# A change to a kernel

A Trainium2 kernel in raw Bass. Each change is traced through the code before it is run; then its result is given, and at the end why.

## The inputs

From the reference program:

~~~python
kernel_name = 'mk_gnn_preln_d4_gnn_r16_18b6f2'
~~~

The reference program's inputs, by name, type and shape:

~~~text
x: float32 [3125, 128]
src: int32 [100000]
dst: int32 [100000]
edge_attr_16: float32 [100000, 16]
edge_type_8: int32 [100000]
edge_weight: float32 [100000]
L0_gnn_W: float32 [128, 128]
L0_gnn_att_src: float32 [8, 16]
L0_gnn_att_dst: float32 [8, 16]
L0_gnn_bias: float32 [128]
L0_gnn_gamma: float32 [128]
L0_gnn_beta: float32 [128]
L1_gnn_comp1: float32 [8, 8]
L1_gnn_V1: float32 [8, 128, 128]
L1_gnn_bias1: float32 [128]
L1_gnn_comp2: float32 [8, 8]
L1_gnn_V2: float32 [8, 128, 128]
L1_gnn_bias2: float32 [128]
L2_gnn_Wq: float32 [128, 512]
L2_gnn_bq: float32 [512]
L2_gnn_Wk: float32 [128, 512]
L2_gnn_bk: float32 [512]
L2_gnn_Wv: float32 [128, 512]
L2_gnn_bv: float32 [512]
L2_gnn_Wskip: float32 [128, 128]
L2_gnn_bskip: float32 [128]
L2_gnn_Wbeta: float32 [384]
L2_gnn_gn_weight: float32 [128]
L2_gnn_gn_bias: float32 [128]
L2_gnn_gn_mean_scale: float32 [128]
L3_gnn_ee_w1: float32 [16, 128]
L3_gnn_ee_b1: float32 [128]
L3_gnn_ee_g1: float32 [128]
L3_gnn_ee_bb1: float32 [128]
L3_gnn_ee_w2: float32 [128, 128]
L3_gnn_ee_b2: float32 [128]
L3_gnn_mlp_w1: float32 [128, 128]
L3_gnn_mlp_b1: float32 [128]
L3_gnn_mlp_g1: float32 [128]
L3_gnn_mlp_bb1: float32 [128]
L3_gnn_mlp_w2: float32 [128, 128]
L3_gnn_mlp_b2: float32 [128]
L3_gnn_mlp_g2: float32 [128]
L3_gnn_mlp_bb2: float32 [128]
~~~

## The kernel

This version passes the check below. Parts that the changes do not touch are left out, as marked.

~~~python
from contextlib import ExitStack
import concourse.bass as bass
from concourse import mybir
F32 = mybir.dt.float32
I32 = mybir.dt.int32
ALU = mybir.AluOpType
ACT = mybir.ActivationFunctionType
AX_X = mybir.AxisListType.X
P = 128
N = 3125
E = 100000
D = 128
NT = -(-N // P)
NLAST = N - (NT - 1) * P
NP = NT * P
# ... lines 16 to 18 left out
K = 2 * SS
# ... lines 20 to 26 left out
R_REL = 8
TW = 32
NB = 2 * ST
TN = -(-N // TW)
TN4 = 4 * NT
PC, PB = 8, 110
PR = PC * PB
# ... lines 34 to 36 left out
NW = NT * D
ARENA = 30720
def build(nc, t, out):
    ctx = ExitStack()
    with ctx:
# ... lines 42 to 44 left out
        def sem(name):
            stage_sems.append(nc.alloc_semaphore(name=name))
            return stage_sems[-1]
        def end_stage():
            nc.clear_and_free_semaphores(stage_sems)
            stage_sems.clear()
            nc.all_engine_barrier()
        def dram(name, shape, dt=F32):
            return nc.dram_tensor(name, shape, dt, kind="Internal").ap()
        X = sb("X", [P, NW])
        H = sb("H", [P, NW])
        HT = sb("HT", [P, NP])
# ... lines 57 to 59 left out
        idx_pair, npair = idx_a[:, 0:PR], idx_b[0:1, 0:PR]
# ... lines 61 to 68 left out
        att = sb("att", [P, K * 8])
        ident = sb("ident", [P, P])
# ... lines 71 to 75 left out
        A = sb("arena", [P, ARENA])
        PS = ctx.enter_context(nc.psum_tensor("PS", [P, 4096], F32))
# ... lines 78 to 83 left out
        tab_rel = dram("tab_rel", [NP * R_REL, D])
        tab_x = dram("tab_x", [NP, D])
        tab_h = dram("tab_h", [NP, D])
        tab_u = dram("tab_u", [TN4, P, P])
        c_rows = dram("c_rows", [4, NP])
        a_rows = dram("a_rows", [TN4, P])
        pair_key = dram("pair_key", [1, NB])
        pair_n = dram("pair_n", [PC, PB], I32)
# ... lines 92 to 94 left out
        edge_sum = dram("edge_sum", [P, NW])
        rel_w = dram("rel_w", [2, P, R_REL * D])
        EW = small[0:17, 0:D]
# ... lines 98 to 102 left out
        def v3(ap, n=D):
            return ap.rearrange("p (t f) -> p t f", f=n)
        def bc_in(ap, n):
            return ap.unsqueeze(len(ap.shape)).to_broadcast(list(ap.shape) + [n])
        def bc_mid(ap, n):
            return ap.unsqueeze(1).to_broadcast([ap.shape[0], n, ap.shape[1]])
# ... lines 109 to 120 left out
        class Chain:
            def __init__(self, name, eng):
                self.sem, self.n, self.eng = sem(name), 0, eng
            def __call__(self, ins):
                self.n += 1
                ins.then_inc(self.sem, 1)
                self.eng.wait_ge(self.sem, self.n)
        def node_view(dram_ap, full):
            if full:
# ... lines 130 to 136 stand in the diff
            mu, var, std = A[:, N0:N0 + NT], A[:, N0 + 32:N0 + 32 + NT], A[:, N0 + 64:N0 + 64 + NT]
            sq, es = A[:, N0 + 128:N0 + 128 + NW], A[:, N0 + 128 + NW:N0 + 128 + 2 * NW]
            with nc.Block() as block:
                if table:
                    @block.sync
                    def _(sp):
                        sp.dma_start(es, edge_sum).then_inc(s_e, 16)
                        sp.dma_start(idx_last, t["src_t"]).then_inc(s_ix, 16)
                        rows = tab_h.rearrange("(t p) f -> p t f", p=P)
                        for g, (a, b) in enumerate(GROUPS):
                            sp.wait_ge(s_h, g + 1)
                            sp.dma_start(rows[:, a:b, :], v3(H[:, a * D:b * D])).then_inc(s_o, 16)
                        sp.wait_ge(s_o, 112)
                        sp.wait_ge(s_ix, 16)
                if then:
                    @block.sync
                    def _(sp):
# ... lines 154 to 163 stand in the diff
                        dve.tensor_tensor(v3(H[:, a * D:b * D]), v3(X[:, a * D:b * D]), bc_in(mu[:, a:b], D),
                                          ALU.subtract).then_inc(s_cen, 1)
                    for g, (a, b) in enumerate(GROUPS):
                        dve.wait_ge(s_sq, g + 1)
                        ins = dve.tensor_reduce(var[:, a:b], v3(sq[:, a * D:b * D]), AX_X, ALU.add)
# ... lines 169 to 174 left out
                    for a, b in GROUPS:
                        ins = dve.scalar_tensor_tensor(v3(H[:, a * D:b * D]), v3(H[:, a * D:b * D]), 0.0,
                                                       bc_in(std[:, a:b], D), ALU.max, ALU.mult)
                        if table:
                            ch(ins)
                            ins = dve.tensor_tensor(H[:, a * D:b * D], H[:, a * D:b * D], es[:, a * D:b * D], ALU.add)
                        ins.then_inc(s_h, 1)
                    if then:
# ... lines 183 to 195 stand in the diff
                            nc.scalar.copy(HT[:, a * P:b * P], PS[:, a * P:b * P]).then_inc(s_te, 1)
                    if then:
                        then.scalar(act)
# ... lines 199 to 212 stand in the diff
        def project_tiles(pe, srcT, w, s_out, s_in=None):
            for g in range(7):
                if s_in is not None:
                    pe.wait_ge(s_in, g + 1)
# ... lines 217 to 219 left out
                ins.then_inc(s_out, 1)
        def node_sum(pe, src, dst, s_in, s_out):
            for g, (first, last) in enumerate(GROUPS):
                pe.wait_ge(s_in, g + 1)
# ... lines 224 to 226 left out
            ins.then_inc(s_out, 1)
        def stage_begin():
            s_x, s_row, s_zero = sem("s_x"), sem("s_row"), sem("s_zero")
# ... lines 230 to 240 left out
            jf, ej, nf, base, oob = (A[:, 2144 + 4 * i:2148 + 4 * i] for i in range(5))
# ... lines 242 to 245 left out
            s_cen, s_sq, s_var, s_std, s_h, s_t, s_te = (sem("n0" + x) for x in
                                                         ("_cen", "_sq", "_var", "_std", "_h", "_t", "_te"))
            s_w, s_mm, s_ev, s_st, s_tab, s_ad = (sem("g0_" + x) for x in ("w", "mm", "ev", "st", "tab", "ad"))
            o = 12288
            mu, lvar, std = A[:, o:o + NT], A[:, o + 32:o + 32 + NT], A[:, o + 64:o + 64 + NT]
            sq = A[:, o + 128:o + 128 + NW]
            o += 128 + NW
            tab = A[:, o:o + NT * 136].rearrange("p (t f) -> p t f", f=136)
# ... lines 254 to 259 left out
            with nc.Block() as block:
                @block.sync
                def _(sp):
# ... lines 263 to 265 left out
                    sp.dma_start(v3(X[:, 0:(NT - 1) * D]), node_view(t["x"], True)).then_inc(s_x, 16)
# ... lines 267 to 291 left out
                def _(pool):
# ... lines 293 to 299 left out
                    nc.gpsimd.affine_select(out=lastmask[:], in_=ones[:], compare_op=ALU.is_ge, fill=0.0,
                                            base=NLAST - 1, pattern=[[0, P]], channel_multiplier=-1).then_inc(s_const, 1)
# ... lines 302 to 327 left out
                def _(dve):
# ... lines 329 to 368 left out
                    for a, b in GROUPS:
                        dve.scalar_tensor_tensor(v3(H[:, a * D:b * D]), v3(H[:, a * D:b * D]), 0.0,
                                                 bc_in(std[:, a:b], D), ALU.max, ALU.mult).then_inc(s_h, 1)
# ... lines 372 to 379 left out
                    dve.wait_ge(s_w, 48)
# ... lines 381 to 394 left out
                def _(pe):
# ... lines 396 to 399 left out
                    pe.wait_ge(s_w, 48)
                    project_tiles(pe, HT, w, s_mm, s_te)
                    pe.wait_ge(s_slot, 1)
                    for i, src in enumerate((sl[0], sl[1], raw[2])):
                        for g in range(2):
                            pe.wait_ge(s_ev, min(2 * i + g + 1, 7))
                            for b in range(4):
                                o = (2 * i + g) * 512 + b * JB
                                ins = nc.tensor.transpose(PS[:, o:o + JB],
                                                          src[0:JB, b * SUPER + g * P:b * SUPER + (g + 1) * P],
# ... lines 410 to 417 stand in the diff
            G = A[:, o:o + RG * 1024]
            o += RG * 1024
            Y = [A[:, o + 8 * WY * i:o + 8 * WY * (i + 1)].rearrange("p (k f) -> p k f", f=WY) for i in range(2)]
            o += 16 * WY
            GE = A[:, o:o + NQ * 1024]
            assert o + NQ * 1024 <= 29000
            M, MW = ([att[:, 2048 * j + 1024 * i:2048 * j + 1024 * (i + 1)] for i in range(2)] for j in range(2))
            pos, need = HT[0:1, 0:SS].bitcast(I32), HT[0:1, SS:SS + SETS].bitcast(I32)
# ... lines 426 to 428 left out
            m_done, w_done, sum_done, add_done, z_done, r_done, s_ones, s_pos, s_ew = (
                sem("s2_" + x) for x in ("m", "w", "s", "a", "z", "r", "one", "pos", "ew"))
            with nc.Block() as block:
                @block.sync
                def _(sp):
# ... lines 434 to 439 stand in the diff
                        if s >= NQ:
                            sp.wait_ge(z_done, s - NQ + 1)
                        steps = load_tiles(mybir.EngineType.SP, estep, 4 * s, ST - 1)
                        for u, e in enumerate(steps):
# ... lines 444 to 447 left out
                    sp.wait_ge(s_ew, 48)
                @block.gpsimd
                def _(pool):
                    for g in range(GROUPS_N):
                        if g >= RG:
                            pool.wait_ge(sum_done, 4 * (g - RG + 7))
                        for c in range(8 * g, min(8 * g + 8, 2 * ST)):
                            o = (c % (8 * RG)) * D
                            pool.indirect_dma_start(
                                out=G[:, o:o + D], out_offset=None, in_=table,
# ... lines 458 to 461 left out
                                pool.sem_inc(landed, 1)
                    last = GROUPS_N - 1
                    pool.wait_ge(full[last % RG], 128 * (last // RG) + 16 * (2 * ST - 8 * last))
# ... lines 465 to 470 stand in the diff
                            act.wait_ge(sum_done, 4 * (s - 1))
                        for v in range(2):
                            b = 2048 + (s % 2) * 1024 + v * 512
# ... lines 474 to 482 left out
                def _(pe):
                    def features(s):
# ... lines 485 to 487 left out
                            pe.wait_ge(r_done, s - 1)
                        for k in range(8):
                            b = 2048 + (s % 2) * 1024 + k * P
# ... lines 491 to 496 stand in the diff
                        if s + 1 < SETS:
                            features(s + 1)
                        at = load_tiles(mybir.EngineType.PE, pos, s * 4, 4 * RG - 1)
# ... lines 500 to 503 left out
                        for u, e in enumerate(at):
# ... lines 505 to 517 left out
                def _(dve):
                    ch = Chain("s2_c", dve)
                    ch(dve.memset(GE[0:32, :], 1.0))
                    for y in Y:
                        ch(dve.memset(y[:, :, D:WY], 1.0))
                    dve.sem_inc(s_ones, 1)
# ... lines 524 to 529 stand in the diff
                        for k in range(8):
                            c = 8 * s + k
                            ins = dve.tensor_scalar(M[s % 2][:, k * P:(k + 1) * P], iota_row[:], drel[:, c:c + 1], None,
                                                    ALU.is_equal)
                        ins.then_inc(m_done, 1)
                    onehots(0)
# ... lines 536 to 541 stand in the diff
                            dve.wait_ge(sum_done, ss + 1)
                            for v, (lo, hi) in enumerate(((0, W // 2), (W // 2, W))):
                                if ss or v:
                                    dve.wait_ge(add_done, 2 * ss + v)
                                a = ACC[:, bass.ds(n * W + lo, hi - lo)]
                                dve.tensor_tensor(a, a, PS[:, u * 512 + lo:u * 512 + hi], ALU.add).then_inc(add_done, 1)
            return ACC
        def stage_gat(ad, aside):
            LAG, RG = 8, 12
            CH = SETS // 4
            RS, W = 4, 136
# ... lines 553 to 559 left out
            ACC = A[:, o + 6144:o + 6144 + NT * W]
# ... lines 561 to 663 left out
                def _(pool):
                    for s in range(SETS):
                        if s >= RG:
                            pool.wait_ge(y_done, s - RG + 1)
                        for k in range(7 if picked(s) else 8):
                            o = ((s % RG) * 8 + k) * 136
                            pool.indirect_dma_start(
                                out=G[:, o:o + 136], out_offset=None, in_=tab0,
                                in_offset=bass.IndirectOffsetOnAxis(ap=idx_src[:, 8 * s + k:8 * s + k + 1], axis=0)
                            ).then_inc(full[s % RG], 16)
# ... lines 674 to 1004 left out
                def _(sp):
                    sp.dma_start(v3(first), bias.unsqueeze(0).unsqueeze(0).to_broadcast([P, 4, D])).then_inc(s_first, 16)
                    aside.loads(sp)
                    aside.stores(sp)
                @block.scalar
                def _(act):
                    aside.scalar(act)
                    plan.scalar(act)
                @block.gpsimd
                def _(pool):
                    for g in range(GROUPS_N):
                        if g >= RG:
                            pool.wait_ge(sum_done, g - RG + 7)
                        for c in range(8 * g, min(8 * g + 8, 2 * ST)):
                            o = (c % (8 * RG)) * D
                            pool.indirect_dma_start(
                                out=G[:, o:o + D], out_offset=None, in_=table,
                                in_offset=bass.IndirectOffsetOnAxis(ap=idx_row[:, c:c + 1], axis=0)
                            ).then_inc(full[g % RG], 16)
# ... lines 1024 to 1090 left out
                def _(sp):
                    for q in range(QUADS):
                        if q >= 2:
                            sp.wait_ge(sel_act, NA * (q - 1))
                            sp.wait_ge(sel_dve, ND * (q - 1))
                        sp.dma_start(SRC[q % 2].rearrange("p (u e) -> p u e", u=4),
                                     last_src[q, :, 3, P:2 * P].unsqueeze(0).to_broadcast([P, 4, P])
                                     ).then_inc(s_src[q % 2], 16)
                @block.gpsimd
                def _(pool):
                    for g in range(GROUPS_N):
                        if g >= RG:
                            pool.wait_ge(sum_done, g - RG + 7)
                        for c in range(8 * g, 8 * g + gathers(g)):
                            o = (c % (8 * RG)) * D
                            pool.indirect_dma_start(
                                out=G[:, o:o + D], out_offset=None, in_=table,
                                in_offset=bass.IndirectOffsetOnAxis(ap=idx_last[:, c:c + 1], axis=0)
                            ).then_inc(full[g % RG], 16)
# ... lines 1110 to 1215 left out
        def bn_vector(dve, ch, Z, gamma, beta, v, mean_scale=None, by_group=None):
# ... lines 1217 to 1251 left out
        def stage_gat_end(ACC):
            s_w = sem("g1_w")
# ... lines 1254 to 1258 left out
            bias, gam, bet, mean, var, std = (A[:, o + D * i:o + D * (i + 1)] for i in range(6))
            with nc.Block() as block:
                @block.sync
                def _(sp):
                    bcast_load(sp, bias, t["L0_gnn_bias"]).then_inc(s_w, 16)
                    bcast_load(sp, gam, t["L0_gnn_gamma"]).then_inc(s_w, 16)
                    bcast_load(sp, bet, t["L0_gnn_beta"]).then_inc(s_w, 16)
                @block.vector
                def _(dve):
# ... lines 1268 to 1274 left out
                    dve.wait_ge(s_w, 48)
                    for a, b in GROUPS:
                        z = v3(Z[:, a * D:b * D])
                        dve.tensor_tensor(z, z, bc_mid(bias, b - a), ALU.add).then_inc(bn[0], 1)
                    ch(dve.tensor_tensor(X[:], X[:], H[:], ALU.add))
                    dve.wait_ge(bn[0], len(GROUPS))
# ... lines 1281 to 1283 left out
                def _(pe):
                    bn_tensor(pe, Z, SQ, bn)
                @block.scalar
                def _(act):
                    bn_scalar(act, Z, SQ, var, std, bn)
        class RelRows:
            def __init__(self):
                self.s_ix = sem("rr_ix")
                self.typ = att[:, 0:2 * ST].bitcast(I32)
# ... lines 1293 to 1295 left out
            def vector(self, dve):
                dve.wait_ge(self.s_ix, 32)
                dve.scalar_tensor_tensor(idx_row, idx_row, float(R_REL), self.typ, ALU.mult, ALU.add)
        class RelTable:
            def __init__(self, name, i, base, beside=None, ahead=None):
                self.i, self.beside, self.ahead = i, beside, ahead
                self.s_w, self.s_mm, self.s_ea, self.s_ev = (sem(name + x) for x in ("_w", "_mm", "_ea", "_ev"))
                self.s_out = [sem(f"{name}_o{j}") for j in range(4)]
                self.wr = A[:, base:base + 1024]
                self.tb = [A[:, base + 1024 * (j + 1):base + 1024 * (j + 2)] for j in range(4)]
            def sync(self, sp, s_h):
                tab3 = tab_rel.rearrange("(t p r) o -> t p (r o)", p=P, r=R_REL)
                sp.dma_start(self.wr, rel_w[self.i]).then_inc(self.s_w, 16)
                if self.ahead:
                    self.ahead.loads(sp)
                for a in range(NT):
                    sp.wait_ge(self.s_ea, a + 1)
                    sp.wait_ge(self.s_ev, a + 1)
                    sp.dma_start(tab3[a], self.tb[a % 4]).then_inc(self.s_out[a % 4], 16)
                    if a == NT - 4 and self.beside:
                        self.beside.stores(sp)
                for j in range(4):
# ... lines 1318 to 1327 stand in the diff
            def vector(self, dve):
                for a in range(NT):
                    if a == 8 and self.ahead:
                        self.ahead.vector(dve)
                    dve.wait_ge(self.s_mm, a + 1)
                    if a >= 4:
                        dve.wait_ge(self.s_out[a % 4], 16 * (a // 4))
                    b = (a % 4) * 1024
                    dve.tensor_copy(self.tb[a % 4][:, 0:512], PS[:, b:b + 512]).then_inc(self.s_ev, 1)
            def scalar(self, act):
                for a in range(NT):
                    act.wait_ge(self.s_mm, a + 1)
                    if a >= 4:
                        act.wait_ge(self.s_out[a % 4], 16 * (a // 4))
                    b = (a % 4) * 1024 + 512
                    nc.scalar.copy(self.tb[a % 4][:, 512:1024], PS[:, b:b + 512]).then_inc(self.s_ea, 1)
            def tensor(self, pe, s_te):
                pe.wait_ge(self.s_w, 16)
                for a in range(NT):
                    if a < 4:
                        pe.wait_ge(s_te, min(2 * a + 2, 7))
# ... lines 1349 to 1355 left out
                    ins.then_inc(self.s_mm, 1)
        def stage_rel_end(name, then):
            s_h, s_t, s_te = (sem(name + x) for x in ("_h", "_t", "_te"))
            with nc.Block() as block:
                @block.sync
                def _(sp):
                    then.sync(sp, s_h)
                @block.gpsimd
                def _(pool):
                    then.gpsimd(pool)
                @block.vector
                def _(dve):
                    for a, b in GROUPS:
                        dve.tensor_scalar(H[:, a * D:b * D], PS[:, a * D:b * D], 0.0, None, ALU.max).then_inc(s_h, 1)
                    then.vector(dve)
                @block.tensor
                def _(pe):
                    transpose_tiles(pe, H, s_h, s_t)
                    then.tensor(pe, s_te)
                @block.scalar
                def _(act):
                    for g in range(7):
                        a, b = 512 * g, min(512 * g + 512, NP)
# ... lines 1379 to 1483 stand in the diff
                    ins = nc.tensor.matmul(PS[:, o + h * P:o + (h + 1) * P], self.wq[:, h * P:(h + 1) * P],
                                           self.wk[:, h * 129:h * 129 + P], start=True, stop=True)
                ins.then_inc(self.s_b7, 1)
                pe.wait_ge(self.s_b7e, 1)
                for h in range(4):
                    nc.tensor.matmul(PS[:, o + 4 * h:o + 4 * h + 4], self.wq[:, h * P:(h + 1) * P], self.bk,
# ... lines 1490 to 1493 left out
                pe.wait_ge(self.s_pr, 1)
                nc.tensor.matmul(PS[0:4, o + 32:o + 36], self.prod, ones[:, 0:4], start=True, stop=True
                                 ).then_inc(self.s_b7, 1)
                pe.wait_ge(self.s_sr, 16)
                for half in range(2):
                    pe.wait_ge(self.s_b7e, 2 + half)
                    for u in range(4):
                        c = 4 * half + u
# ... lines 1502 to 1508 stand in the diff
                act.wait_ge(self.s_b7, 2)
                nc.scalar.activation(self.v, PS[:, o:o + 16:5], ACT.Copy, scale=scale)
                nc.scalar.activation(self.b, PS[:, o + 16:o + 32:5], ACT.Copy, scale=scale)
                nc.scalar.activation(self.beta, PS[0:4, o + 32:o + 33], ACT.Copy, scale=scale).then_inc(self.s_b7e, 1)
                for half in range(2):
# ... lines 1514 to 1521 stand in the diff
                    pe.wait_ge(s_te, g + 1)
                    for h in range(4):
                        i = 4 * g + h
                        if i < 7:
                            pe.wait_ge(s_te, i + 1)
                        else:
                            self.moved(pe, i - 7)
                        nc.tensor.matmul(PS[:, (i % 7) * 512:(i % 7) * 512 + n], self.m[:, h * P:(h + 1) * P], x,
                                         start=True, stop=True).then_inc(self.s_u, 1)
                    if g:
                        pe.wait_ge(self.s_ce, g)
                    nc.tensor.matmul(PS[0:4, 3584:3584 + n], self.v, x, start=True, stop=True).then_inc(self.s_c, 1)
# ... lines 1534 to 1538 left out
            def scalar(self, act):
                for g in range(7):
                    if g >= 4:
                        act.wait_ge(self.s_uo[g % 4], 16)
                    for h in (0, 2):
                        act.wait_ge(self.s_u, 4 * g + h + 1)
                        o, src = self.move(g, h)
                        nc.scalar.activation(o, src, ACT.Identity, bias=self.b[:, h:h + 1]).then_inc(self.s_ua, 1)
                    act.wait_ge(self.s_c, g + 1)
                    n = self.width(g)
# ... lines 1549 to 1555 stand in the diff
                    for h in (1, 3):
                        dve.wait_ge(self.s_u, 4 * g + h + 1)
                        o, src = self.move(g, h)
                        dve.tensor_scalar(o, src, self.b[:, h:h + 1], None, ALU.add).then_inc(self.s_uv, 1)
        def stage_attention():
            NG, RG, RU, W = PR // 4, 12, 6, 129
            ACC = A[:, 0:TN4 * W]
            o = TN4 * W
# ... lines 1564 to 1572 left out
            T = [A[:, o + 4 * W * i:o + 4 * W * (i + 1)].rearrange("p (u e) -> p u e", e=W) for i in range(2)]
# ... lines 1574 to 1594 left out
            with nc.Block() as block:
                @block.sync
                def _(sp):
                    sp.dma_start(nf, pair_nf.rearrange("c p -> (c p)").unsqueeze(0).to_broadcast([P, PR])
                                 ).then_inc(s_nf, 16)
                    sp.dma_start(ct.rearrange("t (h n) -> t h n", h=4),
                                 c_rows[:, 0:TN * TW].rearrange("h (t n) -> t h n", n=TW)).then_inc(s_ct, 16)
# ... lines 1602 to 1614 left out
                def _(pool):
                    for g in range(NG):
                        if g >= RG:
                            pool.wait_ge(sum_done, 2 * (g - RG + 1))
                        for u in range(4):
                            o = ((g % RG) * 4 + u) * W
                            pool.indirect_dma_start(
                                out=G[:, o:o + D], out_offset=None, in_=tab_x,
                                in_offset=bass.IndirectOffsetOnAxis(ap=idx_pair[:, 4 * g + u:4 * g + u + 1], axis=0)
                            ).then_inc(full[g % RG], 16)
# ... lines 1625 to 1681 left out
                def _(act):
# ... lines 1683 to 1698 left out
                    def weights(g):
# ... lines 1700 to 1702 left out
                        for u in range(4):
                            ins = nc.scalar.activation(PT[g % 2][:, u * P:(u + 1) * P], T[g % 2][:, u, 0:P], ACT.Exp,
                                                       bias=rr[g % 4][:, 2 * u + 1:2 * u + 2], scale=-1.0)
# ... lines 1706 to 1788 left out
        def stage_transformer_end(ACC):
            names = ("w", "zn", "zt", "ze", "at", "ae", "o", "oe", "ske", "tm", "gr", "pk", "sig", "gin", "gelu")
            s_w, s_zn, s_zt, s_ze, s_at, s_ae, s_o, s_oe, s_ske, s_tm, s_gr, s_pk, s_sig, s_gin, s_gelu = (
# ... lines 1792 to 1809 left out
            with nc.Block() as block:
# ... lines 1811 to 1874 left out
                def _(pool):
                    for c in range(NT):
                        pool.wait_ge(s_tm, 2 * c + 2)
                        sk = SK[:, c * D:(c + 1) * D]
                        nc.gpsimd.tensor_tensor(sk, sk, OUT[:, c * D:(c + 1) * D], ALU.subtract).then_inc(s_pk, 1)
                @block.vector
                def _(dve):
# ... lines 1882 to 1887 left out
                    def normalise(g):
                        lo, hi = GROUPS[g]
# ... lines 1890 to 1933 left out
        class PairPlan:
            def __init__(self):
                self.s_ld, self.s_key, self.s_kb, self.s_n, self.s_st = (
                    sem("pp_" + x) for x in ("ld", "key", "kb", "n", "st"))
                self.last = H[0:1, 800:800 + NB].bitcast(I32)
                self.key, self.step = H[0:1, 1600:1600 + NB], H[0:1, 2400:2400 + NB]
                self.one = HT[0:1, 4 * ST:4 * ST + NB]
                self.keyb, self.junk = H[0:PB, 0:NB], H[0:PB, 800:800 + NB]
                o = 2784
                self.jf, self.ej, self.nf, self.oob = (HT[0:PB, o + PC * i:o + PC * (i + 1)] for i in range(4))
                self.n_i = HT[0:PB, o + 4 * PC:o + 5 * PC].bitcast(I32)
# ... lines 1945 to 1981 left out
        class PairRows:
            def __init__(self):
                self.s_g, self.s_d, self.s_s, self.s_st = (sem("pr_" + x) for x in ("g", "d", "s", "st"))
                w = PC * P
                self.di, self.si = (A[0:PB, w * i:w * (i + 1)].bitcast(I32) for i in range(2))
                self.df, self.sf = (A[0:PB, w * i:w * (i + 1)] for i in (2, 3))
# ... lines 1988 to 2009 left out
        class RelationWeights:
            def __init__(self, base):
                self.s_wl, self.s_wr, self.s_ws = (sem("e_" + x) for x in ("wl", "wr", "ws"))
                self.v = [A[:, base + 2112 * i:base + 2112 * i + 1024] for i in range(2)]
                self.wr = [A[:, base + 2112 * i + 1024:base + 2112 * i + 2048] for i in range(2)]
                self.cb = [A[:, base + 2112 * i + 2048:base + 2112 * i + 2112] for i in range(2)]
                assert base + 4224 <= ARENA
# ... lines 2017 to 2026 left out
            def vector(self, dve):
                ch = Chain("e_relc", dve)
                def relation_weights(i, first, last):
                    dve.wait_ge(self.s_wl, 64)
                    for b in range(first, last):
                        for r in range(R_REL):
                            o, src = self.wr[i][:, r * D:(r + 1) * D], self.v[i][:, b * D:(b + 1) * D]
# ... lines 2034 to 2044 left out
        class EdgeStatistics:
            def __init__(self):
# ... lines 2047 to 2072 left out
            def scalar(self, act):
                act.wait_ge(self.s_var, 1)
                nc.scalar.activation(self.std, self.var, ACT.Sqrt).then_inc(self.s_std, 1)
# ... lines 2076 to 2100 left out
            def vector(self, dve):
# ... lines 2102 to 2115 left out
                def centre():
# ... lines 2117 to 2121 left out
                    a3 = self.at.rearrange("p (q f) -> p q f", f=16)
# ... lines 2123 to 2143 left out
        def stage_mlp(Z):
# ... lines 2145 to 2154 left out
            s_w, s_h, s_t, s_te, s_back, s_out, s_st = (sem("m_" + x) for x in ("w", "h", "t", "te", "back", "out", "st"))
            s_mm, s_y, s_mean, s_sq, s_var, s_std, s_sc, s_z = (
                [sem(f"m{i + 1}_{x}") for i in range(2)] for x in ("mm", "y", "mean", "sq", "var", "std", "sc", "z"))
            with nc.Block() as block:
# ... lines 2159 to 2187 left out
                def _(act):
                    for g, (lo, hi) in enumerate(cols):
                        act.wait_ge(s_t, g + 1)
                        nc.scalar.copy(HT[:, lo:hi], PS[:, lo:hi]).then_inc(s_te, 1)
                    act.wait_ge(s_w, 128)
                    for i in range(2):
                        for g, (lo, hi) in enumerate(cols):
                            act.wait_ge(s_mm[i], g + 1)
# ... lines 2196 to 2208 left out
                def _(dve):
                    ch = Chain("m_c", dve)
                    for lo, hi in GROUPS:
                        c = slice(lo * D, hi * D)
                        dve.tensor_tensor(Z[:, c], PS[:, c], H[:, c], ALU.add).then_inc(s_h, 1)
                    dve.wait_ge(s_w, 128)
# ... lines 2215 to 2227 left out
                    for g, (first, last) in enumerate(GROUPS):
                        dve.wait_ge(s_back, g + 1)
                        n, c = (NLAST if g == 6 else P), slice(first * D, last * D)
                        dve.tensor_tensor(Z[0:n, c], PS[0:n, c], X[0:n, c], ALU.add).then_inc(s_out, 1)
        ad = stage_begin()
        end_stage()
        ACC = stage_gat(ad, RelationWeights(24576))
        end_stage()
        stage_gat_end(ACC)
        end_stage()
        stage_norm("n1", then=RelTable("r1", 0, 16384, ahead=RelRows()))
        end_stage()
        stage_sum("s1", tab_rel, t["L1_gnn_bias1"], EdgeStatistics(), PairPlan())
# ... lines 2241 to 2251 stand in the diff
        stage_transformer_end(ACC)
        end_stage()
        stage_norm("n3", table=True)
        end_stage()
        stage_last_sum("s5", tab_h)
        end_stage()
        stage_mlp(A[:, 0:NW])
        end_stage()
def kernel(x, src, dst, edge_attr_16, edge_type_8, edge_weight, **weights):
# ... lines 2261 to 2277 left out
    wk = np.asarray(weights["L2_gnn_Wk"]).reshape(D, 4, D).transpose(2, 1, 0)
    bk = np.asarray(weights["L2_gnn_bk"]).reshape(4, D).T
# ... lines 2280 to 2292 left out
~~~

## The check

Each version is built for the chip and then run in the instruction-level simulator with its race detector on. The run must end, and the outputs must be finite and agree with the reference within bounds. A version can fail by a data race, a semaphore race, a deadlock, NaN or inf, wrong values, a read of memory that it has not written, or a refusal by the build. The simulator fills memory that was never written with NaN and refuses most reads of bytes that still belong to an earlier tile.

## Change 1, to the kernel above

~~~diff
--- before.py
+++ after.py
@@ -130,7 +130,7 @@
                 return dram_ap[0:(NT - 1) * P, :].rearrange("(t p) f -> p t f", p=P)
             return dram_ap[(NT - 1) * P:N, :]
         GROUPS = [(4 * g, min(4 * g + 4, NT)) for g in range(7)]
-        def stage_norm(name, table=False, then=None):
+        def stage_norm(name, table=False, then=None, beside=None):
             s_cen, s_sq, s_var, s_std, s_h, s_t = (sem(name + x) for x in ("_cen", "_sq", "_var", "_std", "_h", "_t"))
             s_e, s_o, s_te, s_ix = (sem(name + x) for x in ("_e", "_o", "_te", "_ix"))
             N0 = 23000
@@ -154,10 +154,16 @@
                         then.sync(sp, s_h)
                     @block.gpsimd
                     def _(pool):
+                        if beside:
+                            beside.gpsimd(pool)
                         then.gpsimd(pool)
+                        if beside:
+                            beside.gpsimd_last(pool)
                 @block.vector
                 def _(dve):
                     ch = Chain(name + "_c", dve)
+                    if beside:
+                        beside.vector(dve)
                     ch(dve.tensor_reduce(mu, v3(X[:]), AX_X, ALU.add))
                     ch(dve.tensor_scalar(mu, mu, 1.0 / D, None, ALU.mult))
                     for a, b in GROUPS:
@@ -183,13 +189,15 @@
                         then.vector(dve)
                 @block.scalar
                 def _(act):
-                    if then:
-                        then.scalar_first(act)
+                    if beside:
+                        beside.scalar(act)
                     for g, (a, b) in enumerate(GROUPS):
                         act.wait_ge(s_cen, g + 1)
                         nc.scalar.activation(sq[:, a * D:b * D], H[:, a * D:b * D], ACT.Square).then_inc(s_sq, 1)
                     act.wait_ge(s_var, 1)
                     nc.scalar.activation(std, var, ACT.Sqrt).then_inc(s_std, 1)
+                    if beside:
+                        beside.scalar_out(act, sq)
                     if not table:
                         for g, (a, b) in enumerate(GROUPS):
                             act.wait_ge(s_t, g + 1)
@@ -199,14 +207,16 @@
                 if not table:
                     @block.tensor
                     def _(pe):
-                        if then:
-                            then.tensor_first(pe)
-                        transpose_tiles(pe, H, s_h, s_t)
+                        if beside:
+                            beside.tensor(pe)
+                        transpose_tiles(pe, H, s_h, s_t, beside.s_out if beside else None)
                         if then:
                             then.tensor(pe, s_te)
-        def transpose_tiles(pe, src, s_in, s_out):
+        def transpose_tiles(pe, src, s_in, s_out, s_free=None):
             for g in range(7):
                 pe.wait_ge(s_in, g + 1)
+                if s_free is not None:
+                    pe.wait_ge(s_free, g + 1)
                 for a in range(4 * g, min(4 * g + 4, NT)):
                     ins = nc.tensor.transpose(PS[:, a * P:(a + 1) * P], src[:, a * D:(a + 1) * D], ident[:])
                 ins.then_inc(s_out, 1)
@@ -410,8 +420,9 @@
                                                           ident[0:JB, 0:JB])
                             ins.then_inc(s_tp, 1)
             return ad
+        QUERY_M = att[:, 5128:5640], att[:, 5640:5644], att[:, 5644:5648], att[0:4, 5648:5649]
         EDGE_W = [A[:, 29000 + D * i:29000 + D * (i + 1)] for i in range(3)]
-        def stage_edges(table, edge_w):
+        def stage_edges(table, edge_w, ahead):
             RG, GROUPS_N, W, WY = 16, -(-ST // 4), 2 * D + 1, D + 1
             ACC = A[:, 0:NT * W]
             o = 6432
@@ -434,6 +445,7 @@
                     sp.dma_start(EDGE_W[0], t["L3_gnn_ee_w2"]).then_inc(s_ew, 16)
                     bcast_load(sp, EDGE_W[1], t["L3_gnn_ee_b2"]).then_inc(s_ew, 16)
                     bcast_load(sp, EDGE_W[2], t["L1_gnn_bias2"]).then_inc(s_ew, 16)
+                    ahead.sync(sp)
                     sp.wait_ge(s_ones, 1)
                     for s in range(SETS):
                         q = s % NQ
@@ -465,6 +477,7 @@
                     pool.sem_inc(landed, 1)
                 @block.scalar
                 def _(act):
+                    ahead.scalar(act)
                     for s in range(SETS):
                         act.wait_ge(z_done, s + 1)
                         if s >= 2:
@@ -491,6 +504,7 @@
                             ins = nc.tensor.matmul(PS[:, b:b + P], GE[0:17, (q * 8 + k) * P:(q * 8 + k + 1) * P],
                                                    edge_w, start=True, stop=True)
                         ins.then_inc(z_done, 1)
+                    ahead.tensor(pe)
                     features(0)
                     pe.wait_ge(s_pos, 3)
                     for s in range(SETS):
@@ -524,6 +538,7 @@
                     needed_groups(dve, need, s_pos)
                     dve.tensor_scalar(pos, estep[:], 4 * RG - 1, None, ALU.bitwise_and).then_inc(s_pos, 1)
                     ch(dve.memset(ACC, 0.0))
+                    ahead.vector(dve)
                     def onehots(s):
                         if s >= 2:
                             dve.wait_ge(sum_done, 4 * (s - 1))
@@ -536,6 +551,9 @@
                     for s in range(SETS):
                         if s + 1 < SETS:
                             onehots(s + 1)
+                        if s == 24:
+                            dve.wait_ge(s_ew, 48)
+                            dve.tensor_tensor(v3(X[:]), v3(X[:]), bc_mid(EDGE_W[2], NT), ALU.add)
                         tiles = load_tiles(mybir.EngineType.DVE, ntile, s * 4, NT - 1)
                         for u, n in enumerate(tiles):
                             ss = 4 * s + u
@@ -1318,10 +1336,6 @@
                     sp.wait_ge(self.s_out[j], 16 * len(range(j, NT, 4)))
                 if self.beside:
                     self.beside.finish(sp)
-            def tensor_first(self, pe):
-                pass
-            def scalar_first(self, act):
-                pass
             def gpsimd(self, pool):
                 if self.beside:
                     self.beside.gpsimd(pool)
@@ -1379,105 +1393,66 @@
                         act.wait_ge(s_t, g + 1)
                         nc.scalar.copy(HT[:, a:b], PS[:, a:b]).then_inc(s_te, 1)
                     then.scalar(act)
-        def stage_edge_sum(name, ACC, base):
-            s_b, s_t, s_te, s_mm, s_me, s_o = (sem(name + x) for x in ("_b", "_t", "_te", "_mm", "_me", "_o"))
-            a3 = ACC.rearrange("p (t f) -> p t f", f=257)
-            FT, S = (A[:, base + NW * i:base + NW * (i + 1)] for i in range(2))
-            o = base + 2 * NW
-            w2, b2, bias = EDGE_W
-            assert o <= 29000
-            with nc.Block() as block:
-                @block.sync
-                def _(sp):
-                    sp.wait_ge(s_me, 7)
-                    sp.dma_start(edge_sum, S).then_inc(s_o, 16)
-                    sp.wait_ge(s_o, 16)
-                @block.tensor
-                def _(pe):
-                    for g in range(8):
-                        if g < 7:
-                            if g >= 4:
-                                pe.wait_ge(s_te, g - 3)
-                            for a in range(*GROUPS[g]):
-                                b = (g % 4) * 512 + (a % 4) * P
-                                ins = nc.tensor.transpose(PS[:, b:b + P], a3[:, a, D:2 * D], ident[:])
-                            ins.then_inc(s_t, 1)
-                        if g == 0:
-                            continue
-                        c = g - 1
-                        pe.wait_ge(s_te, c + 1)
-                        if c >= 4:
-                            pe.wait_ge(s_me, c - 3)
-                        for a in range(*GROUPS[c]):
-                            b = 2048 + (c % 4) * 512 + (a % 4) * P
-                            ins = nc.tensor.matmul(PS[:, b:b + P], FT[:, a * P:(a + 1) * P], w2, start=True, stop=True)
-                        ins.then_inc(s_mm, 1)
-                @block.scalar
-                def _(act):
-                    for g, (lo, hi) in enumerate(GROUPS):
-                        act.wait_ge(s_t, g + 1)
-                        b = (g % 4) * 512
-                        nc.scalar.copy(FT[:, lo * P:hi * P], PS[:, b:b + (hi - lo) * P]).then_inc(s_te, 1)
-                @block.vector
-                def _(dve):
-                    ch = Chain(name + "_c", dve)
-                    dve.tensor_tensor(v3(S), bc_in(a3[:, :, 2 * D], D), bc_mid(b2, NT), ALU.mult).then_inc(s_b, 1)
-                    ch(dve.tensor_tensor(v3(X[:]), a3[:, :, 0:D], v3(X[:]), ALU.add))
-                    ch(dve.tensor_tensor(v3(X[:]), v3(X[:]), bc_mid(bias, NT), ALU.add))
-                    dve.wait_ge(s_b, 1)
-                    for g, (lo, hi) in enumerate(GROUPS):
-                        dve.wait_ge(s_mm, g + 1)
-                        b = 2048 + (g % 4) * 512
-                        c = S[:, lo * D:hi * D]
-                        dve.tensor_tensor(c, c, PS[:, b:b + (hi - lo) * D], ALU.add).then_inc(s_me, 1)
-        class Queries:
+        class EdgeSum:
+            def __init__(self, name, ACC):
+                self.s_t, self.s_te, self.s_mm, self.s_out, self.s_x, self.s_b, self.s_s = (
+                    sem(name + x) for x in ("_t", "_te", "_mm", "_out", "_x", "_b", "_s"))
+                self.a3 = ACC.rearrange("p (t f) -> p t f", f=257)
+                o = TN4 * 129 + 28
+                self.ft = A[:, o:o + NW]
+                self.sum = att[:, 1024:1024 + NW]
+            def vector(self, dve):
+                dve.tensor_tensor(v3(X[:]), self.a3[:, :, 0:D], v3(X[:]), ALU.add).then_inc(self.s_x, 1)
+                dve.wait_ge(self.s_x, 1)
+            def tensor(self, pe):
+                for g in range(7):
+                    for a in range(*GROUPS[g]):
+                        ins = nc.tensor.transpose(PS[:, a * P:(a + 1) * P], self.a3[:, a, D:2 * D], ident[:])
+                    ins.then_inc(self.s_t, 1)
+                for g in range(7):
+                    pe.wait_ge(self.s_te, g + 1)
+                    for a in range(*GROUPS[g]):
+                        ins = nc.tensor.matmul(PS[:, a * P:(a + 1) * P], self.ft[:, a * P:(a + 1) * P], EDGE_W[0],
+                                               start=True, stop=True)
+                    ins.then_inc(self.s_mm, 1)
+            def scalar(self, act):
+                for g, (lo, hi) in enumerate(GROUPS):
+                    act.wait_ge(self.s_t, g + 1)
+                    nc.scalar.copy(self.ft[:, lo * P:hi * P], PS[:, lo * P:hi * P]).then_inc(self.s_te, 1)
+            def scalar_out(self, act, products):
+                self.products = products
+                for g, (lo, hi) in enumerate(GROUPS):
+                    act.wait_ge(self.s_mm, g + 1)
+                    nc.scalar.copy(products[:, lo * D:hi * D], PS[:, lo * D:hi * D]).then_inc(self.s_out, 1)
+            def gpsimd(self, pool):
+                nc.gpsimd.tensor_tensor(v3(self.sum), bc_in(self.a3[:, :, 2 * D], D), bc_mid(EDGE_W[1], NT), ALU.mult
+                                        ).then_inc(self.s_b, 1)
+                pool.wait_ge(self.s_x, 1)
+                pool.wait_ge(self.s_t, 7)
+                pool.wait_ge(self.s_b, 1)
+            def gpsimd_last(self, pool):
+                pool.wait_ge(self.s_out, 7)
+                nc.gpsimd.tensor_tensor(self.sum, self.sum, A[:, 23128:23128 + NW], ALU.add).then_inc(self.s_s, 1)
+        class QueryWeights:
             def __init__(self):
-                (self.s_w, self.s_sr, self.s_np, self.s_tab, self.s_pr, self.s_b7, self.s_b7e, self.s_u, self.s_ua,
-                 self.s_uv, self.s_c, self.s_ce, self.s_co) = (
-                    sem("q_" + x) for x in ("w", "sr", "np", "tab", "pr", "b7", "b7e", "u", "ua", "uv", "c", "ce", "co"))
-                self.s_uo = [sem(f"q_uo{j}") for j in range(4)]
-                o = TN4 * 129 + 28
-                self.u = [A[:, o + 2048 * j:o + 2048 * (j + 1)] for j in range(4)]
-                o += 8192
-                self.wq, self.wk, self.bq = A[:, o:o + 512], A[:, o + 512:o + 1028], A[:, o + 1028:o + 1032]
-                o += 1032
-                self.m, self.v, self.b = A[:, o:o + 512], A[:, o + 512:o + 516], A[:, o + 516:o + 520]
-                self.beta, self.prod = A[0:4, o + 520:o + 521], A[:, o + 524:o + 528]
-                assert o + 528 <= 23000
-                self.crow = A[0:4, 26500:26500 + NP]
-                self.src = att[0:PB, 0:PC * P]
+                self.s_w, self.s_sr, self.s_pr, self.s_b7, self.s_b7e = (
+                    sem("qw_" + x) for x in ("w", "sr", "pr", "b7", "b7e"))
+                o = 4096
+                self.wq, self.wk, self.bq = att[:, o:o + 512], att[:, o + 512:o + 1028], att[:, o + 1028:o + 1032]
+                self.m, self.v, self.b, self.beta = QUERY_M
+                self.prod = HT[:, 1560:1564]
+                self.src = HT[0:PB, 528:528 + PC * P]
                 self.bk = self.wk.rearrange("c (h f) -> c h f", h=4)[:, :, P]
-            def width(self, g):
-                return min(512, NP - 512 * g)
-            def moved(self, eng, i):
-                eng.wait_ge(self.s_uv if i % 2 else self.s_ua, 2 * (i // 4) + i % 4 // 2 + 1)
-            def sync(self, sp, s_h):
+            def sync(self, sp):
                 sp.dma_start(self.wq, t["wq_t"]).then_inc(self.s_w, 16)
                 sp.dma_start(self.wk, t["wkb_t"]).then_inc(self.s_w, 16)
                 sp.dma_start(self.bq, t["bq_t"]).then_inc(self.s_w, 16)
                 sp.dma_start(self.src.rearrange("p (c e) -> p c e", c=PC), pair_s.rearrange("(c p) e -> p c e", c=PC)
                              ).then_inc(self.s_sr, 16)
-                sp.dma_start(npair, pair_n.rearrange("c p -> (c p)").unsqueeze(0)).then_inc(self.s_np, 16)
-                sp.wait_ge(s_h, 7)
-                sp.dma_start(tab_x.rearrange("(t p) f -> p t f", p=P), v3(H[:])).then_inc(self.s_tab, 16)
-                for g in range(7):
-                    n = self.width(g)
-                    self.moved(sp, 4 * g + 2)
-                    self.moved(sp, 4 * g + 3)
-                    sp.dma_start(tab_u[16 * g:16 * g + n // TW].rearrange("t f c -> f t c"),
-                                 self.u[g % 4][:, 0:4 * n].rearrange("f (t c) -> f t c", c=P)).then_inc(self.s_uo[g % 4], 16)
-                sp.wait_ge(self.s_ce, 7)
-                sp.dma_start(c_rows, self.crow).then_inc(self.s_co, 16)
-                for g in range(4):
-                    sp.wait_ge(self.s_uo[g], 16 * len(range(g, 7, 4)))
-                sp.wait_ge(self.s_co, 16)
-                sp.wait_ge(self.s_tab, 16)
-                sp.wait_ge(self.s_np, 16)
-            def gpsimd(self, pool):
-                pool.wait_ge(self.s_w, 48)
-                nc.gpsimd.tensor_tensor(self.prod, self.bk, self.bq, ALU.mult).then_inc(self.s_pr, 1)
-                nc.gpsimd.memset(A[:, 0:TN4 * 129], 0.0)
-            def tensor_first(self, pe):
+            def vector(self, dve):
+                dve.wait_ge(self.s_w, 48)
+                dve.tensor_tensor(self.prod, self.bk, self.bq, ALU.mult).then_inc(self.s_pr, 1)
+            def tensor(self, pe):
                 o = 3584
                 pe.wait_ge(self.s_w, 48)
                 for h in range(4):
@@ -1502,7 +1477,8 @@
                         ins = nc.tensor.transpose(PS[:, o + u * PB:o + (u + 1) * PB], self.src[:, c * P:(c + 1) * P],
                                                   ident[0:PB, 0:PB])
                     ins.then_inc(self.s_b7, 1)
-            def scalar_first(self, act):
+                pe.wait_ge(self.s_b7e, 4)
+            def scalar(self, act):
                 o, scale = 3584, -(float(D) ** -0.5)
                 act.wait_ge(self.s_b7, 1)
                 nc.scalar.activation(self.m, PS[:, o:o + 512], ACT.Copy, scale=scale).then_inc(self.s_b7e, 1)
@@ -1514,8 +1490,44 @@
                     act.wait_ge(self.s_b7, 3 + half)
                     nc.scalar.copy(idx_pair[:, 4 * PB * half:4 * PB * (half + 1)], PS[:, o:o + 4 * PB]
                                    ).then_inc(self.s_b7e, 1)
+        class Queries:
+            def __init__(self, edges):
+                self.edges = edges
+                self.s_np, self.s_tab, self.s_u, self.s_ua, self.s_uv, self.s_c, self.s_ce, self.s_co = (
+                    sem("q_" + x) for x in ("np", "tab", "u", "ua", "uv", "c", "ce", "co"))
+                self.s_uo = [sem(f"q_uo{j}") for j in range(4)]
+                o = TN4 * 129 + 28
+                self.u = [A[:, o + 2048 * j:o + 2048 * (j + 1)] for j in range(4)]
+                assert o + 8192 <= 23000
+                self.m, self.v, self.b, self.beta = QUERY_M
+                self.crow = A[0:4, 26500:26500 + NP]
+            def width(self, g):
+                return min(512, NP - 512 * g)
+            def moved(self, eng, i):
+                eng.wait_ge(self.s_uv if i % 2 else self.s_ua, 2 * (i // 4) + i % 4 // 2 + 1)
+            def sync(self, sp, s_h):
+                sp.dma_start(npair, pair_n.rearrange("c p -> (c p)").unsqueeze(0)).then_inc(self.s_np, 16)
+                sp.wait_ge(s_h, 7)
+                sp.dma_start(tab_x.rearrange("(t p) f -> p t f", p=P), v3(H[:])).then_inc(self.s_tab, 16)
+                for g in range(7):
+                    n = self.width(g)
+                    self.moved(sp, 4 * g + 2)
+                    self.moved(sp, 4 * g + 3)
+                    sp.dma_start(tab_u[16 * g:16 * g + n // TW].rearrange("t f c -> f t c"),
+                                 self.u[g % 4][:, 0:4 * n].rearrange("f (t c) -> f t c", c=P)).then_inc(self.s_uo[g % 4], 16)
+                    if g == 4:
+                        sp.wait_ge(self.edges.s_s, 1)
+                        sp.dma_start(edge_sum, self.edges.sum).then_inc(self.s_tab, 16)
+                sp.wait_ge(self.s_ce, 7)
+                sp.dma_start(c_rows, self.crow).then_inc(self.s_co, 16)
+                for g in range(4):
+                    sp.wait_ge(self.s_uo[g], 16 * len(range(g, 7, 4)))
+                sp.wait_ge(self.s_co, 16)
+                sp.wait_ge(self.s_tab, 32)
+                sp.wait_ge(self.s_np, 16)
+            def gpsimd(self, pool):
+                nc.gpsimd.memset(A[:, 0:TN4 * 129], 0.0)
             def tensor(self, pe, s_te):
-                pe.wait_ge(self.s_b7e, 4)
                 for g in range(7):
                     n = self.width(g)
                     x = HT[:, 512 * g:512 * g + n]
@@ -1549,7 +1561,6 @@
                     nc.scalar.activation(self.crow[:, 512 * g:512 * g + n], PS[0:4, 3584:3584 + n], ACT.Identity,
                                          bias=self.beta).then_inc(self.s_ce, 1)
             def vector(self, dve):
-                dve.wait_ge(self.s_b7e, 2)
                 for g in range(7):
                     if g >= 4:
                         dve.wait_ge(self.s_uo[g % 4], 16)
@@ -2241,11 +2252,10 @@
         end_stage()
         stage_rel_end("b1", RelTable("r2", 1, 16384, PairRows()))
         end_stage()
-        ACC = stage_edges(tab_rel, EW)
+        ACC = stage_edges(tab_rel, EW, QueryWeights())
         end_stage()
-        stage_edge_sum("b2", ACC, 8192)
-        end_stage()
-        stage_norm("n2", then=Queries())
+        edges = EdgeSum("b2", ACC)
+        stage_norm("n2", then=Queries(edges), beside=edges)
         end_stage()
         ACC = stage_attention()
         end_stage()
~~~

### Trace

1. Hunks in order.
 - `stage_norm` gains `beside`, called on Pool (before and after `then.gpsimd`), DVE, ACT (`scalar`, `scalar_out`) and PE. `scalar_first`/`tensor_first` go.
 - `transpose_tiles` gains `s_free`.
 - `QUERY_M` names att columns 5128 to 5649.
 - `stage_edges` takes `ahead`: calls on SP, ACT, PE and DVE, plus an X += `EDGE_W[2]` at s == 24.
 - `RelTable` loses two empty methods.
 - `stage_edge_sum` becomes class `EdgeSum`: ft at A[12928:16128], sum at att[1024:4224], PSUM columns 0 to 3199, seven semaphores.
 - `QueryWeights` splits off: wq/wk/bq at att[4096:5128], prod and src in HT, PSUM bank 7.
 - `Queries` keeps u, crow and the other DMAs, and adds the `edge_sum` store. `dve.wait_ge(self.s_b7e, 2)` goes.
 - The calls at the bottom change to match.

2. `QueryWeights` space. `M, MW` cover att columns 0 to 4095. wq is 4096:4608, wk 4608:5124, bq 5124:5128, m 5128:5640, v to 5644, b to 5648, beta 5648:5649. They do not meet. att is K*8 wide. The SS line is cut, but 2*ST index columns cover 100000 edges, so K is at least about 782 and att at least 6256 wide. In HT, `need` ends at SS+SETS, about 490; src is 528:1552 and prod 1560:1564. No overlap is visible.

3. Does `idx_pair` (idx_a), now written during `stage_edges`, hit the index list being gathered? The alias lines are left out. `npair`, in idx_b, is still loaded only in n2, which fits `idx_row` living in idx_b. The printed lines show no conflict.

4. PSUM bank 7 in `stage_edges`. `features(s)` writes 2048 + (s%2)*1024 + k*P, so s = 1 reaches bank 7. `ahead.tensor(pe)` comes first and now ends with `pe.wait_ge(self.s_b7e, 4)`. The ACT increments are m 1, beta 2, halves 3 and 4. Each PE rewrite of the bank sits behind waits of 1, 2 and 3. DVE adds touch only u*512, banks 0 to 3. Order holds.

5. Cycle in `stage_edges`? SP issues the four loads before `sp.wait_ge(s_ones, 1)`. DVE reaches `ahead.vector` after its memsets and waits only for s_w 48, three DMAs of 16. PE needs s_pr (DVE), s_sr (DMA) and s_b7e (ACT); ACT needs s_b7 (PE), counts 1, 2, 3, 4. All of it advances. pair_s was produced by `PairRows` in the stage before, across a barrier.

6. X at s == 24: `dve.wait_ge(s_ew, 48)` covers `EDGE_W[2]`, and no printed line of the stage touches X otherwise. The sum then equals the old one apart from rounding order. The stage barrier precedes the next read.

7. n2, `EdgeSum` on PE and ACT. For g = 0, transposes fill columns 0:512, s_t 1; ACT copies to ft, s_te 1; the matmul waits s_te 1, refills bank 0, s_mm 1; ACT `scalar_out` copies to sq, s_out 1; `transpose_tiles` waits s_h 1 and s_out 1. For g = 6 one tile, columns 3072:3200, counts 7. At no point are two engines in one bank without a wait. ACT overwrites sq after `act.wait_ge(s_var, 1)`; the increment line is cut, but the sqrt already depends on every reduction.

8. ft against u. `self.u` starts at 12928, the same bytes as ft. ACT has seen s_mm 7 before it moves any u. DVE writes u after s_u from a later matmul; the Trainium skill's TensorE page says matmuls complete in program order, so the ft reads are over. Closed.

9. Pool's memset of A[0:12900] clears ACC (6425 columns). Ahead of it stand s_x 1 (DVE read columns 0:128), s_t 7 (PE read 128:256) and s_b 1 (Pool's own read of column 256). All three readers are covered, and ft at 12928 is clear of it. Both gpsimd operands are in SBUF, legal.

10. Store of the sum: `gpsimd_last` waits s_out 7, adds A[23128:26328], increments s_s; SP waits s_s 1 at g == 4, then stores. `s_tab` gets 16+16 and is waited at 32 only. Pool never waits for SP, so no cycle.

11. `EDGE_W` now stays live in n2. `EDGE_W[i]` = A[:, 29000+128i : ...], so [0] is 29000:29128 and [1] is 29128:29256. `self.crow = A[0:4, 26500:26500 + NP]` is 26500:29700 on partitions 0 to 3. They overlap. ACT writes crow at g = 4: 28548:29060, inside `EDGE_W[0]`; g = 5: 29060:29572, across all of `EDGE_W[1]`.

12. `EDGE_W[0]` is read by the PE matmuls, and ACT passed `act.wait_ge(self.s_mm, g + 1)` for all seven. Ordered.

13. `EDGE_W[1]` is read by Pool in `nc.gpsimd.tensor_tensor(... bc_mid(EDGE_W[1], NT) ...).then_inc(self.s_b, 1)`. Is ACT's g = 5 write behind it? s_b is waited on only by Pool. Pool's other increment, s_s, is waited on only by SP, after it issues the g = 4 u store. ACT at g = 5 waits s_uo[1] at 16, the store of g = 1, issued before that wait; at s_u it waits on PE, whose chain runs through s_te, s_out, s_ua, s_uv and s_ce. DVE at g = 5 likewise waits s_uo[1]. DVE's s_h chain rests on s_x, s_sq and s_std. None holds a Pool increment. Formerly s_pr tied Pool in here, and EDGE_W was dead by then. So nothing orders Pool's read before ACT's write: a write-after-read race on partitions 0 to 3, columns 29128:29256.

14. In time Pool's multiply starts with the stage and ACT's g = 5 write comes far later, so values would normally be right. Only a detector that follows semaphore order reports it.

15. Weighing: spaces, banks, counts and progress hold, and values should match. The one fault is the crow write at g = 5 over `EDGE_W[1]` without any edge from Pool's s_b to ACT. The forecast is a data race in stage n2; a pass remains possible if the detector looks only at accesses that overlap in time.

Verdict before the run: it fails with a data race (chance of passing: 30 in 100).

### Result

The version failed with a data race.

~~~text
RaceCondition: Single-core race (core 0)
WRITE(arena) without proper synchronization with prior op READ(arena) which is Pool instruction #2392, but this WRITE is only synchronized with Pool instructions through #2391.
Prior Instruction I-66618 :  PL TensorTensor out=[dt.float32@att_set+1024:[[6656, 128], [1, 3200]]] in=[dt.float32@arena_set+256:[[30720, 128], [257, 25], [0, 128]], dt.float32@arena_set+29128:[[30720, 128], [0, 25], [1, 128]]] op=AluOpType.mult  update:S[b2_b]++1
Current Instruction I-66794 : ACT Activation wait:S[q_c]>=6 out=[dt.float32@arena_set+29060:[[30720, 4], [1, 512]]] in=[dt.float32@PS_set+3584:[[4096, 4], [1, 512]], dt.float32@att_set+5648:[[6656, 4], [1, 1]], 1, 0] func=ActivationFunctionType.Identity  update:S[q_ce]++1
~~~

## Trying a fix

Step 13 found it: Pool's READ is the `s_b` multiply (`b2_b`) on `arena_set+29128`, `EDGE_W[1]`; ACT's WRITE at 29060, 512 wide with `q_c` at 6, is `crow` at g = 5. ACT needs `s_b` 1 before that write; the other three `EDGE_W` and `crow` overlaps are ordered.

~~~diff
--- before.py
+++ after.py
@@ -1559,4 +1559,6 @@
                     act.wait_ge(self.s_c, g + 1)
                     n = self.width(g)
+                    if g == 5:
+                        act.wait_ge(self.edges.s_b, 1)
                     nc.scalar.activation(self.crow[:, 512 * g:512 * g + n], PS[0:4, 3584:3584 + n], ACT.Identity,
                                          bias=self.beta).then_inc(self.s_ce, 1)
~~~

`s_b` is incremented when Pool's multiply completes, so its read of `EDGE_W[1]` precedes the g = 5 write. That multiply is Pool's first instruction in the stage and waits for nothing, so the new wait closes no cycle. `s_b` rises once, to 1, and no byte moves. What remains is a fault the stopped run hid, in the late `edge_sum` store or in a later stage; the printed counts and spaces show none. Chance of passing: 88 in 100.

The patched version passed the check.

The run confirms that the wait on `s_b` closes the reported race and that no other fault stops the check; the patched version was not run on a chip. The patch cures the fault. It gives up only ACT's freedom to write `crow` at g = 5 before Pool's multiply completes. Another place to mend is the placement of `EDGE_W`: its 384 columns would fit between column 29700, where `crow` ends, and `ARENA`. Left-out lines may use those columns.

## Why change 1 failed

The deciding rule comes from the Trainium skill's architecture overview: engines run in parallel and only semaphores order them. Before change 1, `stage_edge_sum` read `b2` and `w2` in its own stage, and the barrier in `end_stage()` came before n2 wrote `crow`.

The race is real by that rule. Whether a chip would ever show it is not run: Pool's multiply is issued early in the stage and the write comes late.

The trace in hindsight. Step 13 decided it, with the ranges of step 11. One step is false in a number. Step 2 says `need` "ends at SS+SETS, about 490"; the message shows att 6656 wide, so K is 832, SS is 416 and the end is 416 + SETS, likely 520 with SETS 104 (its line is left out). That still lies below 528, so the conclusion stands. Step 11 is loose in a word: the g = 4 write, 28548 to 29060, covers only columns 29000 to 29060 of `EDGE_W[0]`, and the g = 5 write covers the rest of it. Step 3 rested on left-out alias lines and step 2 on a cut SS line. Steps 14 and 15 left open how the detector judges; the message shows that it follows semaphore order. The patched version passes with the code of steps 3 to 10 unchanged but for the new wait, which bears those steps out for the simulator only.

To carry over. When a change carries a scratch buffer into a later stage that used to start after its last read, compare its byte range with every buffer that stage writes, and for each overlap find what orders the write after the read: a barrier, or a semaphore or chain of semaphores from the reading engine to the writing one.
